# A change to a kernel

A Trainium2 kernel in raw Bass. Each change is traced through the code before it is run; then its result is given, and at the end why.

## The inputs

The reference program's inputs, by name, type and shape:

~~~text
L0_attn_x: float32 [8, 1024, 128]
L0_attn_W_in: float32 [512, 128]
L0_attn_conv_w: float32 [256, 4]
L0_attn_conv_b: float32 [256]
L0_attn_W_x: float32 [96, 256]
L0_attn_W_dt: float32 [256, 64]
L0_attn_b_dt: float32 [256]
L0_attn_A_log: float32 [256, 16]
L0_attn_Dp: float32 [256]
L0_attn_W_out: float32 [128, 256]
L0_ffn_Wqkv: float32 [384, 128]
L0_ffn_bqkv: float32 [384]
L0_ffn_Wo: float32 [128, 128]
L0_ffn_bo: float32 [128]
L0_ffn_g1: float32 [128]
L0_ffn_be1: float32 [128]
L0_ffn_g2: float32 [128]
L0_ffn_be2: float32 [128]
L0_ffn_Wg: float32 [8, 128]
L0_ffn_W1: float32 [8, 128, 512]
L0_ffn_b1: float32 [8, 512]
L0_ffn_W2: float32 [8, 512, 128]
L0_ffn_b2: float32 [8, 128]
~~~

## The kernel

This version passes the check below. Parts that the changes do not touch are left out, as marked.

~~~python
from contextlib import ExitStack
import concourse.bass as bass
from concourse import mybir
ALU = mybir.AluOpType
ACT = mybir.ActivationFunctionType
AX = mybir.AxisListType
F32 = mybir.dt.float32
BF16 = mybir.dt.bfloat16
I32 = mybir.dt.int32
P = 128
SEQS, LENGTH, D = 8, 1024, 128
DI, NST, RANK, TAPS = 256, 16, 64, 4
HEADS, HD, EXPERTS, DF = 4, 32, 8, 512
# ... lines 14 to 16 left out
STEPS = SEQS * LENGTH // HALF
CH = DI // P
TT = HALF // P
# ... lines 20 to 24 left out
POS = BLK // SEQS
CAP = SEQS * LENGTH + P
# ... lines 27 to 30 left out
def group_rows(x1):
    v = x1.rearrange("(h s q l w) d -> h q l s (w d)", h=2, s=SEQS, q=GROUPS // 2, w=GT)
    return [v[j // (GROUPS // 2), j % (GROUPS // 2)] for j in range(GROUPS)]
def mamba(nc, sem, carrier, banks, pairs, sel, ident, half_neg, x, xt, w_in_t, conv_rows, per_channel, w_x_t, w_dt_t, w_out_t, x1, c_rows, rs, late_loads, s_late,
          biases, bias_parts, biases_in, bias_chain, w, arena, front, S, v_rows):
    ctx = ExitStack()
    def sb(name, shape, dt=F32):
        return ctx.enter_context(nc.sbuf_tensor(name, shape, dt))
    with ctx:
# ... lines 40 to 52 left out
        w_dt = sb("w_dt", [P, DI])
        aneg = sb("aneg", [P, CH, NST])
        w_out = sb("w_out", [P, CH, D])
# ... lines 56 to 62 stand in the diff
        dbc = sb("dbc", [P, HALF])
        sp = front["xT"].rearrange("p (c l) -> p c l", c=CH)
        def both(first, second):
            return [first.rearrange("p (a b) -> p a b", a=second.shape[1]), second[:, :, :]]
# ... lines 67 to 75 left out
        hstate = sb("hstate", [P, (STEPS + SEQS) * NST * CH])
        abuf = sb("abuf", [P, RING, CH, HALF])
        at = 2 * 4 * ROW
        hbuf = arena[:, at:at + RING * CH * HALF].rearrange("p (r c l) -> p r c l", r=RING, c=CH)
        at += RING * CH * HALF
        crep = arena[:, at:at + RING * HALF].rearrange("p (r l) -> p r l", r=RING)
        cm = sb("cm", [P, CM_RING, CH, HALF])
# ... lines 83 to 89 stand in the diff
        x1t = front["x1t"][:, :, :]
        quarters = arena[:, :].rearrange("p (a x) -> p a x", a=4)
        s_win = sem("w_in_loaded")
# ... lines 93 to 101 left out
        s_rows = [sem(f"x_rows_loaded{i}") for i in range(4)]
        s_xt = [sem(f"xT_loaded{i}") for i in range(2)]
        s_fstat = sem("front_stats")
        s_frstd = sem("front_rstd")
        s_avg = sem("w_in_averaged_rstd_spread_and_turned")
        s_rst = sem("rstd_turned_copied")
        s_rs = sem("rstd_stored")
# ... lines 109 to 120 left out
        s_dt = sem("dt_projected")
        s_sp = sem("softplus_exp_and_log")
        s_delta = sem("delta_ready")
        s_u = sem("u_ready")
        s_ut_mm = sem("u_turned")
        s_ut = sem("u_turned_copied")
# ... lines 127 to 142 left out
        s_xres = sem("xres_loaded")
        s_x1 = sem("x1_ready")
        s_x1st = S["x1_stored"]
        block = ctx.enter_context(nc.Block())
        x_t = x.rearrange("(g t p) d -> g p t d", t=TT, p=P)
# ... lines 148 to 155 stand in the diff
            return (g if isinstance(g, int) else g.guaranteed_mod_val) % 2
        def past(g, n):
            return not isinstance(g, int) or g >= n
        def has(g):
            return not isinstance(g, int) or 0 <= g < STEPS
        PRODUCT = (0, 4, 8, 12, 14)
        DIAGONAL = tuple(n for n in range(0, NST, 2) if n not in PRODUCT)
        PE_MADE = CH * (NST - len(PRODUCT))
        def made(g, n):
            g, n = (g - 1, n + NST) if n < 0 else (g, n)
            return PE_MADE * g + CH * (n - sum(p < n for p in PRODUCT))
        def ring_of(g, n):
            return (parity(g) * len(DIAGONAL) + DIAGONAL.index(n)) % 2
        def two_before(g, n):
            i = DIAGONAL.index(n) - 2
            return made(g, DIAGONAL[i]) if i >= 0 else made(g, DIAGONAL[i] - NST)
        def bank_xc(f, c):
            return ps_y[c] if isinstance(f, int) and f == 1 else (m1, m0)[c]
# ... lines 174 to 186 stand in the diff
            def load(dst, src, done):
                sp_.dma_start(dst, src).then_inc(done, 16)
            def load_rows(i, first, last):
                sp_.dma_start(xrows[:, first:last, :, :], x_t[first:last].rearrange("g p t d -> p g t d")).then_inc(s_rows[i], 16)
            def load_first_xT(f):
                sp_.dma_start(xf[:, f, :], xt_t[f]).then_inc(s_xt[f], 16)
# ... lines 193 to 199 stand in the diff
                   .then_inc(s_xt[0], 16)
            def store_rstd(part):
                sp_.wait_ge(s_rst, part + 1)
                sp_.sem_inc(carrier, 1)
                for t in range(TT):
                    sp_.dma_start(rs[part * SEQS:(part + 1) * SEQS, BORDER + t * P:BORDER + (t + 1) * P],
                                  rsT[part][t * BLK + part * SEQS:t * BLK + (part + 1) * SEQS, :]).then_inc(s_rs, 16)
# ... lines 207 to 215 stand in the diff
                sp_.wait_ge(s_x1, t + 1)
                sp_.sem_inc(carrier, 1)
                sp_.dma_start(x1_t[bass.ds(t, 1)].rearrange("o p t d -> (o p) t d"), x1t[:, :, :]).then_inc(s_x1st, 16)
# ... lines 219 to 235 left out
            def clear_kz(j):
                zeros = hstate[:, 0:SEQS * NST * CH]
                sp_.dma_start(quarters[:, j, 0:TT * HEADS * P].rearrange("p (r z) -> p r z", z=SEQS * NST * CH),
                              zeros.unsqueeze(1).broadcast_to([P, TT * HEADS * P // (SEQS * NST * CH), SEQS * NST * CH]))\
# ... lines 240 to 257 left out
            def step(g):
                for n in range(NST):
                    load_c(g, n)
                    if isinstance(g, int) and g == STEPS - 1:
# ... lines 262 to 270 stand in the diff
                        store_x1(g - 2)
                    if n == 7 and has(g + 1):
                        store_c(g + 1)
                    if n == 9 and past(g, 1):
                        load_residual(g - 1)
            load(w_in[:, :], w_in_t, s_win)
            load_rows(0, 0, 1)
# ... lines 278 to 281 left out
            load(w_x[:, :, BROW:P], w_x_t[:, RANK:].rearrange("(c p) r -> p c r", p=P), s_w)
            load(w_dt[0:RANK + 1, :], w_dt_t, s_w)
            load_rows(1, 1, 2)
# ... lines 285 to 299 stand in the diff
            sp_.sem_inc(carrier, 1)
            sp_.dma_start(v_rows[0].rearrange("(i p) d -> p i d", p=P),
                          front["vs"].rearrange("p (a i d) -> p a i d", a=2, i=TT)[:, 0]).then_inc(S["v_stored"], 16)
# ... lines 303 to 310 left out
        def _(pe):
# ... lines 312 to 316 left out
                mm.then_inc(s_avg, 1)
            def turn_rstd(part):
                pe.wait_ge(s_frstd, 2 * part + 6)
# ... lines 320 to 333 stand in the diff
                        pe.wait_ge(s_x1, f - 2)
                for k in taps:
                    mm = pe.matmul(bank_xc(f, c)[:, :], w_tap[:, k, c * P:(c + 1) * P], xnT[:, parity(f), k:k + HALF],
# ... lines 337 to 339 left out
            def z_turned(g):
                if isinstance(g, int) and g == STEPS - 1:
                    pe.wait_ge(s_ut, STEPS)
                    pe.wait_ge(s_x1, STEPS - 2)
                if not past(g, 1):
                    pe.wait_ge(s_ut, 1)
                for half in range(2):
                    if past(g, 1) and has(g + 1):
# ... lines 348 to 369 left out
            def f_dt(f, c):
                if c == 0:
                    pe.wait_ge(s_split, f + 1)
                else:
                    pe.wait_ge(s_bt, f + 1)
                pe.matmul((m1, m0)[c][:, :], w_dt[0:RANK + 1, c * P:(c + 1) * P], dbc[0:RANK + 1, :],
                          start=True, stop=True).then_inc(s_dt, 1)
            def turn_u(f):
                pe.wait_ge(s_u, f + 1)
                for j in range(TT):
                    for c in range(CH):
                        mm = pe.transpose((m1, m0)[j // 2][:, (j % 2 * CH + c) * P:(j % 2 * CH + c + 1) * P],
                                          u[parity(f)][:, c, j * P:(j + 1) * P], ident[:, :])
                mm.then_inc(s_ut_mm, 1)
            def state_in(g, n):
# ... lines 385 to 387 left out
                if isinstance(g, int) and (g, n) == (0, 1):
                    pe.wait_ge(s_rst, 1)
                if n in PRODUCT:
# ... lines 391 to 398 left out
                if n in DIAGONAL:
                    pe.wait_ge(s_diag, g * len(DIAGONAL) + DIAGONAL.index(n) + 1)
# ... lines 401 to 424 left out
            def sum_state(g, n):
                pe.wait_ge(s_cm, g * NST + n + 1)
                for j in range(TT):
                    for c in range(CH):
                        mm = pe.matmul(ps_y[j // 2][:, (j % 2 * CH + c) * P:(j % 2 * CH + c + 1) * P],
                                       cm[:, n % CM_RING, c, j * P:(j + 1) * P], ident[:, :], is_transpose=True,
# ... lines 431 to 438 left out
            def t_project(t):
                pe.wait_ge(s_yg, t + 1)
                if has(t + 2):
                    pe.wait_ge(s_ut, t + 3)
                elif has(t + 1):
                    pe.wait_ge(s_z, 2 * STEPS)
                else:
                    pe.wait_ge(s_x1, t)
                for j in range(TT):
                    for c in range(CH):
                        mm = pe.matmul(m0[:, j * P:(j + 1) * P], yg[:, c, j * P:(j + 1) * P], w_out[:, c, :],
# ... lines 450 to 465 left out
            def project_second(part):
                made, done = (("xT_copied", "q_projected"), ("q_copied", "k_projected"))[part]
                pe.wait_ge(S[made], 2)
                pe.matmul(m1[:, :], w["wqk"][:, part * D:(part + 1) * D], front["xT"][:, HALF:2 * HALF],
                          start=True, stop=True).then_inc(S[done], 1)
# ... lines 471 to 492 left out
            def step(g):
                for n in range(NST):
                    if isinstance(g, int) and g == STEPS - 1:
                        ahead(n)
                    if n < NST - 1:
                        state_in(g, n + 1)
                    elif has(g + 1):
                        state_in(g + 1, 0)
                    if n == 0:
                        if past(g, 1):
                            sum_state(g - 1, NST - 3)
                        z_turned(g)
                    if n == 1 and past(g, 1):
                        sum_state(g - 1, NST - 2)
# ... lines 507 to 513 stand in the diff
                    if n == 4 and has(g + 1):
                        turn_b(g + 1)
                        f_dt(g + 1, 0)
                    if n == 6 and has(g + 1):
                        f_dt(g + 1, 1)
                    if n == 9 and has(g + 1):
                        turn_u(g + 1)
                    if n == 11 and past(g, 1):
                        t_project(g - 1)
                    if n == 6:
                        sum_skip(g)
                    for i in SUMS[n]:
                        sum_state(g, i)
                    if has(g + 2):
                        for c, k in CONV[n]:
                            f_xc(g + 2, c, (k,))
# ... lines 530 to 538 left out
            f_xc(0, 1, range(TAPS))
            pe.wait_ge(s_w, 16 * 3)
            f_dbc(0)
            turn_b(0)
# ... lines 543 to 554 stand in the diff
            fold_w1(0)
            fold_w1(1)
            sum_state(STEPS - 1, NST - 1)
# ... lines 558 to 566 left out
        def _(act):
# ... lines 568 to 571 left out
            def f_root(i, first, last):
                act.wait_ge(s_fstat, stats_done(last - 1))
                if i == 0:
                    act.wait_ge(s_consts, 1)
                root(rstd[:, :, first:last], mv[:, first:last, :, 1].rearrange("p f t -> p t f"), s_frstd, i)
            def t_root(t):
                act.wait_ge(s_tstat, t + 1)
                if past(t, 1):
                    act.wait_ge(s_x1, t)
                root(trstd[:, :], tsq[:, :], s_trstd, t)
            def copy_rsT(part):
                act.wait_ge(s_avg, part + 4)
                act.activation(rsT[part], (ps_bx[2], m0)[part][:, 0:P], ACT.Copy).then_inc(s_rst, 1)
            def f_xc(f):
                if past(f, 2):
                    act.wait_ge(s_u, f - 1)
                    act.wait_ge(s_dbc, f - 1)
                for c in range(CH):
# ... lines 590 to 606 left out
            def f_split(f):
                act.wait_ge(s_dbc, f + 1)
                if past(f, 1):
                    act.wait_ge(s_crows, 16 * f)
                    act.wait_ge(s_dt, 2 * f)
                act.activation(dbc[:, :], m1[:, :], ACT.Identity, bias=ident[:, RANK:RANK + 1]).then_inc(s_split, 1)
            def f_bT(f):
                act.wait_ge(s_bt_mm, f + 1)
                if past(f, 2):
                    act.wait_ge(s_diag, (f - 1) * len(DIAGONAL))
                    act.wait_ge(s_ub, (f - 1) * (NST // 2))
                    act.wait_ge(s_brep, (f - 1) * len(PRODUCT))
# ... lines 619 to 621 left out
            def f_softplus(f):
                if past(f, 1):
                    act.wait_ge(s_delta, f)
                act.wait_ge(s_dt, 2 * f + 2)
# ... lines 626 to 628 left out
            def f_uT(f):
# ... lines 630 to 632 left out
                act.activation(uT[parity(f)][:, :, :], m_pair[:, :, :].rearrange("p h (j d) -> p (h j) d", j=2),
                               ACT.Copy).then_inc(s_ut, 1)
            def decay(g, n):
                k = g * NST + n
                if n == 0:
                    act.wait_ge(s_delta, g + 1)
# ... lines 639 to 644 left out
            def scaled(g, n):
                if n == 1:
                    act.wait_ge(s_bt, g + 1)
                    act.wait_ge(s_ut, g + 1)
# ... lines 649 to 652 left out
                                       scale=bT[:, parity(g), j, n:n + 1])
                i.then_inc(s_ub, 1)
            def t_copy(t):
                act.wait_ge(s_yb, t + 1)
# ... lines 657 to 663 stand in the diff
                if past(t, 1):
                    act.wait_ge(s_trstd, 2 * t)
                for j in range(TT):
                    i = act.activation(yg[:, 0, j * P:(j + 1) * P], m0[:, j * P:(j + 1) * P], ACT.Square, scale=D ** -0.5, accum_out=tsq[:, j:j + 1])
                i.then_inc(s_tstat, 1)
            def norm_ahead(j):
                act.wait_ge(S["b_rstd"], 2 * j + 2)
                if j == 0:
                    act.wait_ge(s_bu, (STEPS - 1) * len(PRODUCT))
# ... lines 673 to 692 left out
            def ahead(n):
# ... lines 694 to 697 left out
                if n == 15:
                    act.wait_ge(S["b_transposed"], 2)
                    act.wait_ge(s_delta, STEPS)
                    act.activation(front["xT"][:, HALF:2 * HALF], m1[:, :], ACT.Copy).then_inc(S["xT_copied"], 1)
                if n == 6:
                    act.wait_ge(S["b_transposed"], 1)
                    act.wait_ge(s_delta, STEPS)
# ... lines 705 to 713 left out
            def step(g):
                for n in range(NST):
                    if isinstance(g, int) and g == STEPS - 1:
                        ahead(n)
                    if n < NST - 1:
# ... lines 719 to 727 stand in the diff
                            f_xc(g + 1)
                        skip(g)
                        z_gate(g)
                        act.preload_act_table_set(LN_SET)
                    if n % 2 == 1 and n < NST - 1:
                        scaled(g, n + 2)
                    elif n % 2 == 1 and has(g + 1):
                        scaled(g + 1, 1)
                    if n == 4 and has(g + 1):
                        f_split(g + 1)
                    if n == 5 and past(g, 1):
                        t_copy(g - 1)
                    if n == 6 and has(g + 1):
                        f_bT(g + 1)
                    if n == 7 and has(g + 1):
                        f_softplus(g + 1)
                    if n == 11 and has(g + 1):
                        f_uT(g + 1)
                    if n == 12 and past(g, 1):
                        t_squares(g - 1)
                        t_root(g - 1)
            act.preload_act_table_set(LN_SET)
            f_root(0, 0, 1)
            act.wait_ge(s_wchan, 16)
            act.activation(aneg[:, :, :], alog, ACT.Exp).then_inc(s_aneg, 1)
            f_root(1, 1, 2)
            f_xc(0)
            act.preload_act_table_set(LN_SET)
            f_split(0)
            f_bT(0)
            act.wait_ge(s_aneg, 1)
# ... lines 759 to 770 stand in the diff
            t_squares(STEPS - 1)
            t_root(STEPS - 1)
        @block.vector
        def _(dve):
            def norm_stats(src, st, mean_var, s_bn, count):
                for t in range(TT):
                    i = dve.bn_stats(st[:, t, :], src(t))
                i.then_inc(s_bn, 1)
                dve.wait_ge(s_bn, 2 * count + 1)
                dve.sem_inc(carrier, 1)
# ... lines 781 to 794 stand in the diff
                for k, (f, t) in enumerate(tiles):
                    s = dve.bn_aggr(mv[:, f, t, :], stat[:, k, :])
                s.then_inc(s_fstat, 1)
# ... lines 798 to 801 left out
            def f_delta(f):
# ... lines 803 to 806 left out
                dve.scalar_tensor_tensor(out=delta[parity(f)][:, :, :], in0=sp[:, :, :], scalar=LINEAR_FROM,
                                         in1=m_pair[:, :, :], op0=ALU.min, op1=ALU.max).then_inc(s_delta, 1)
            def first_u():
                dve.wait_ge(s_delta, 1)
                dve.wait_ge(s_xc, 2)
                dve.tensor_tensor(u[0][:, :, :], delta[0][:, :, :], xc[0][:, :, :], ALU.mult).then_inc(s_u, 1)
            def scan(g, n):
                k = g * NST + n
                dve.wait_ge(s_a, k + 1)
                if past(k, RING):
# ... lines 817 to 828 stand in the diff
                        dve.wait_ge(s_bx, made(g, n) + c + 1)
                    dve.tensor_tensor_scan(hbuf[:, n % RING, c, :], abuf[:, n % RING, c, :], ps_bx[n % 2 * CH + c][:, :],
                                           hstate[:, bass.ds(g * (NST * CH) + n * CH + c, 1)],
                                           ALU.mult, ALU.add).then_inc(s_scan, 1)
            def input_product(g, n):
                if n == 0:
                    dve.wait_ge(s_u, g + 1)
                dve.wait_ge(s_brep, g * len(PRODUCT) + PRODUCT.index(n) + 1)
                if past(g, 1) or n >= 4:
                    dve.wait_ge(s_scan, 2 * (g * NST + n - 2) + 2)
                dve.tensor_tensor(bx_even[:, :, :], u[parity(g)][:, :, :], bx_even[:, 1:2, :].broadcast_to([P, CH, HALF]),
                                  ALU.mult).then_inc(s_bu, 1)
            def gate(t):
                dve.wait_ge(s_y, (t + 1) * NST)
                dve.wait_ge(s_z, 2 * t + 2)
                if past(t, 1):
                    dve.wait_ge(s_yb, t)
                dve.tensor_tensor(ygT[:, :, :], y_pair[:, :, :].rearrange("p h (j d) -> p (h j) d", j=2),
# ... lines 847 to 853 stand in the diff
                    i = dve.scalar_tensor_tensor(out=x1t[:, j, :], in0=m0[:, j * P:(j + 1) * P], scalar=trstd[:, j:j + 1],
                                                 in1=xres[:, j, :], op0=ALU.mult, op1=ALU.add)
                i.then_inc(s_x1, 1)
            def stats_ahead(j):
# ... lines 858 to 860 left out
                norm_stats(lambda i: front["xg"][:, (j * TT + i) * D:(j * TT + i + 1) * D], front["stat"], front["mv"],
# ... lines 862 to 892 left out
            def step(g):
                for n in range(NST):
                    if isinstance(g, int) and g == STEPS - 1:
                        ahead(n)
                    if n >= 1:
# ... lines 898 to 905 stand in the diff
                        f_delta(g + 1)
                    if n == 13 and past(g, 1):
                        t_add(g - 1)
            def split_biases():
                bres = ygT[0:EXPERTS, :, :].rearrange("p t d -> p (t d)")[:, 0:DF]
                bmid = x1t[0:EXPERTS, :, :].rearrange("p t d -> p (t d)")[:, 0:DF // 2].bitcast(BF16)
                first, parts = biases[:, 0:DF], bias_parts[:, 0:DF]
                dve.memset(bias_parts[:, :], 0.0)
                dve.tensor_scalar(first, first, 1.0 / D, None, ALU.mult).then_inc(bias_chain, 1)
                dve.wait_ge(bias_chain, 1)
                dve.tensor_copy(parts[0:EXPERTS, :], first).then_inc(bias_chain, 1)
                dve.wait_ge(bias_chain, 2)
                dve.tensor_tensor(bres, first, parts[0:EXPERTS, :], ALU.subtract).then_inc(bias_chain, 1)
                dve.wait_ge(bias_chain, 3)
                dve.tensor_copy(bmid, bres).then_inc(bias_chain, 1)
                dve.tensor_copy(parts[32:32 + EXPERTS, :], bres).then_inc(bias_chain, 1)
                dve.wait_ge(bias_chain, 5)
                dve.tensor_tensor(parts[64:64 + EXPERTS, :], bres, bmid, ALU.subtract).then_inc(bias_chain, 1)
            dve.memset(w_x[:, :, RANK:BROW], 0.0)
            dve.memset(hstate[:, 0:SEQS * NST * CH], 0.0)
            dve.memset(half_neg[:, :], -0.5)
            dve.memset(eps[:, :], EPS)
# ... lines 928 to 934 stand in the diff
            dve.wait_ge(s_wconv, 16)
# ... lines 936 to 942 stand in the diff
            dve.tensor_scalar(w_mean[:, :], w_mean[:, :], 1.0 / D, None, ALU.mult).then_inc(s_wout, 1)
# ... lines 944 to 956 stand in the diff
            gate(STEPS - 1)
            for e in range(2, 6):
                fold_w1(e)
# ... lines 960 to 963 left out
        def _(pool):
            def f_u(f):
                pool.wait_ge(s_delta, f + 1)
                if past(f, 2):
                    pool.wait_ge(s_bu, (f - 1) * len(PRODUCT))
# ... lines 969 to 975 left out
            def diagonal(g, n):
# ... lines 977 to 979 left out
                if past(g, 1) or DIAGONAL.index(n) >= 2:
# ... lines 981 to 986 left out
            def product(g, n):
                k = g * NST + n
                pool.wait_ge(s_scan, 2 * k + 2)
# ... lines 990 to 996 stand in the diff
            def save(g, n):
                pool.tensor_copy(hstate[:, bass.ds((g + SEQS) * (NST * CH) + (n - 1) * CH, 2 * CH)],
                                 hbuf[:, (n - 1) % RING:n % RING + 1, :, HALF - 1].rearrange("p n c -> p (n c)"))\
                    .then_inc(s_save, 1)
            def select(part):
                pool.wait_ge(s_sel0, 3 + part)
                pool.affine_select(out=sel[:, :, :], in_=sel[:, :, :], compare_op=ALU.not_equal, fill=1.0,
                                   base=-32 * part, pattern=[[-1, EXPERTS], [0, P]],
# ... lines 1005 to 1013 left out
            def masks():
# ... lines 1015 to 1018 left out
                v = mask_l[:, :].rearrange("p (b m l) -> p b m l", m=POS, l=SEQS)
                pool.affine_select(out=v, in_=v, compare_op=ALU.not_equal, fill=1.0, base=0,
                                   pattern=[[0, BLKS], [-1, POS], [0, SEQS]], channel_multiplier=1)\
                    .then_inc(S["masks_made"], 1)
                v = mask_r[:, :, :].rearrange("p h (m l) -> p h m l", l=SEQS)
                pool.affine_select(out=v, in_=v, compare_op=ALU.not_equal, fill=0.0, base=0,
                                   pattern=[[0, GT * HEADS], [-1, POS], [0, SEQS]], channel_multiplier=1)\
# ... lines 1026 to 1031 left out
            def step(g):
                for n in range(NST):
                    if isinstance(g, int) and g == STEPS - 1:
                        ahead(n)
                    if n + 4 in DIAGONAL:
                        diagonal(g, n + 4)
                    if n + 4 - NST in DIAGONAL and has(g + 1):
                        diagonal(g + 1, n + 4 - NST)
                    if n >= 1:
                        product(g, n - 1)
                    elif past(g, 1):
                        product(g - 1, NST - 1)
                    if n % 2 == 0 and n >= 2:
                        save(g, n - 1)
                    elif n == 0 and past(g, 1):
                        save(g - 1, NST - 1)
                    if n == 4 and has(g + 2):
                        normed(g + 2)
                    if n == 8 and has(g + 1):
                        f_u(g + 1)
# ... lines 1052 to 1059 left out
            select(2)
            for n in DIAGONAL:
                if n < 4:
# ... lines 1063 to 1069 stand in the diff
            for j in range(2):
                pool.memset(quarters[:, 2 + j, 0:TT * BLKS * P], 0.0).then_inc(S["cleared"], 1)
QUADS = 18
# ... lines 1073 to 1078 left out
def attention(nc, sem, carrier, banks, pairs, sel, ident, half_neg, w, shared, x1, v_rows, routed, expert_loads, sb, arena, front, S):
# ... lines 1080 to 1087 left out
    before = sb("before", [P, P], BF16)
# ... lines 1089 to 1091 left out
    stat, mv, rstd, shift = (front[n] for n in ("stat", "mv", "rstd", "shift"))
# ... lines 1093 to 1139 left out
    part_ = sb("part", [P, EXPERTS])
# ... lines 1141 to 1144 left out
    first = sb("first", [P, 1])
# ... lines 1146 to 1148 left out
    done = sb("tiles_done", [P, EXPERTS + 1])
    after = sb("place_after_done", [P, 1])
# ... lines 1151 to 1161 left out
    def wide(pair):
        return pair[:, :, 0:2 * WIDE].rearrange("p h (i d) -> p h i d", i=2)
    def later(s, q, made):
        return [j for j in due(s, q) if j >= made]
    def sync(sp):
# ... lines 1167 to 1207 left out
        def load_pads(q):
# ... lines 1209 to 1213 left out
            _, end = nc.values_load_multi_w_load_instructions(
# ... lines 1215 to 1237 left out
    def tensor(pe):
# ... lines 1239 to 1326 left out
        def fold_gate(part):
            if part == 0:
# ... lines 1329 to 1343 left out
        def early_table(part):
            if part == 0:
                pe.wait_ge(S["carried"], 3 * EARLY_GROUPS)
                pe.matmul(a2[:, 2 * P:2 * P + EXPERTS], ones[:, :], cum_h[:, :], start=True, stop=True).then_inc(S["table_summed"], 1)
            elif part == 1:
# ... lines 1349 to 1358 left out
        def late_table(part):
            if part == 0:
                pe.wait_ge(S["carried"], 3 * GROUPS)
                pe.matmul(a2[:, 0:EXPERTS], ones[:, :], cum_h[:, :], start=True, stop=True).then_inc(S["table_summed"], 1)
            elif part == 1:
# ... lines 1364 to 1492 left out
    def vector(dve):
        def stats(src, st, mean_var, s_bn, j):
            for i in range(GT):
                b = dve.bn_stats(st[:, i, :], src(i))
# ... lines 1497 to 1513 left out
        def b_stats(j):
            dve.wait_ge(S[f"xg_loaded{j % 2}"], 16 * (j // 2 + 1))
            dve.wait_ge(S["b_rstd"], roots(j))
            stats(lambda i: xg[:, j % 2, i, :], stat, mv, S["b_stats"], j)
# ... lines 1518 to 1624 left out
        def fold_gate(part):
            if part == 0:
# ... lines 1627 to 1647 left out
        def clear_small():
            dve.memset(done[:, EXPERTS:], 0.0)
# ... lines 1650 to 1654 left out
        def early_table(part):
            chain = S["early_chain"]
            if part == 0:
                dve.wait_ge(S["table_summed"], 1)
                dve.tensor_scalar(more[:, :], a2[:, 2 * P:2 * P + EXPERTS], full128, None, ALU.is_ge).then_inc(chain, 1)
            elif part == 1:
# ... lines 1661 to 1673 left out
            elif part == 2:
                dve.wait_ge(chain, 5)
                dve.tensor_tensor(trow[:, :], at, tfirst[:, :], ALU.subtract)
                dve.tensor_scalar(first[:, :], te[:, :], float(CAP), None, ALU.mult)
                dve.tensor_tensor(done[:, 0:EXPERTS], over[:, :], early[:, :], ALU.min)
                dve.tensor_scalar(cols[:, 0:1], te[:, :], float(EXPERTS - 1), None, ALU.min).then_inc(chain, 1)
                dve.wait_ge(chain, 6)
                dve.tensor_tensor(after[:, :], at, done[:, 0:1], ALU.add).then_inc(chain, 1)
                dve.tensor_scalar(trow[:, :], trow[:, :], float(P), None, ALU.mult).then_inc(chain, 1)
                dve.wait_ge(chain, 8)
                dve.tensor_tensor(cols[:, 1:2], trow[:, :], first[:, :], ALU.add).then_inc(chain, 1)
# ... lines 1685 to 1689 left out
        def late_table(part):
            chain = S["table_chain"]
            tiles = ps_s[:, 0:EXPERTS]
            if part == 0:
# ... lines 1694 to 1698 left out
            elif part == 1:
                dve.wait_ge(S["table_summed"], 5)
                dve.tensor_tensor(rest[:, :], tiles, done[:, 0:EXPERTS], ALU.subtract)
                dve.tensor_tensor(weight[:, :], tiles, done[:, 1:EXPERTS + 1], ALU.subtract).then_inc(chain, 1)
# ... lines 1703 to 1711 left out
            elif part == 2:
# ... lines 1713 to 1715 left out
                dve.tensor_scalar(first[:, :], te[:, :], float(CAP), None, ALU.mult)
                dve.tensor_scalar(cols[:, 0:1], te[:, :], float(EXPERTS - 1), None, ALU.min).then_inc(chain, 1)
                dve.wait_ge(chain, 8)
                dve.scalar_tensor_tensor(out=cols[:, 1:2], in0=trow[:, :], scalar=live[:, 0:1], in1=first[:, :],
# ... lines 1720 to 1821 left out
def experts(nc, sem, banks, sel, ident, half_neg, w, shared, carrier, routed, out, sb, arena, R):
# ... lines 1823 to 1850 left out
    S = {n: sem("D_" + n) for n in names.split()}
    s_rows = [sem(f"D_rows_loaded{i}") for i in range(4)]
# ... lines 1853 to 1859 left out
    def quad_of(table, q, engine, top):
        _, four = nc.values_load_multi_w_load_instructions(
            shared["tiles"][0:1, table, 4 * q:4 * q + 4], engines=[engine], min_val=0, max_val=top,
            skip_runtime_bounds_check_because="the table is clamped to this range where it is made")
        return four
    def sync(sp):
        def load_rows(q):
            if q == 0:
                sp.wait_ge(R["early_chain"], EARLY_STEPS)
                for i in range(4):
                    sp.wait_ge(R[f"rows_scattered{i}"], 16 * 4 * len(range(i, EARLY_GROUPS, 4)))
                    sp.sem_inc(carrier, 1)
            if 4 * q == EARLY_TILES:
                sp.wait_ge(R["table_chain"], TABLE_STEPS)
                sp.wait_ge(R["pad_scattered"], 16 * (EXPERTS + 1))
                sp.sem_inc(carrier, 1)
                for i in range(4):
                    sp.wait_ge(R[f"rows_scattered{i}"], 16 * 4 * GROUPS // 4)
                    sp.sem_inc(carrier, 1)
            first = quad_of(1, q, mybir.EngineType.SP, EXPERTS * CAP)
            if q < 4:
                sp.wait_ge(R["scores"], GROUPS - 1 + q // 2)
                sp.sem_inc(carrier, 1)
            elif q < RINGS:
                sp.wait_ge(R["values_summed"], GROUPS - 3 + q // 2)
                sp.sem_inc(carrier, 1)
            else:
                sp.wait_ge(S["res_ready"], 2 * (q - RINGS + 1))
                sp.sem_inc(carrier, 1)
            for i in range(tiles_of(q)):
                sp.dma_start(rows[:, q % RINGS, i, :], routed[bass.ds(first[i], P), :])\
                  .then_inc(S[f"w1_loaded{i}"] if q == 0 else s_rows[q % 4], 16)
# ... lines 1892 to 1905 left out
        def slot(s):
            if s == -4:
                load_w1(0)
                load_rows(0)
                for t in range(1, W1_RING):
                    load_w1(t)
            for t in tile(s, -2):
                if t >= W1_RING:
                    load_w1(t)
                if t % 4 == (3 if t == EARLY_TILES - 1 else 1) and t // 4 + 1 < QUADS and t != EARLY_TILES - 3:
                    load_rows(t // 4 + 1)
            if s == TILES + 19:
                for i in range(2):
                    sp.wait_ge(S[f"out_scattered{i}"], 16 * sum(tiles_of(q) for q in range(i, QUADS, 2)))
        return slot
    def tensor(pe):
        e = []
        def turn_y(t):
# ... lines 1924 to 1926 left out
            elif i == 0:
                pe.wait_ge(s_rows[q % 4], 16 * sum(tiles_of(r) for r in range(q % 4 or 4, q + 1, 4)))
# ... lines 1929 to 2034 left out
    def vector(dve):
        def stats(src, stat, mv, s_bn, at, s_used, q):
            for i in range(tiles_of(q)):
                b = dve.bn_stats(stat[:, i, :], src(i))
# ... lines 2039 to 2043 left out
            for i in range(tiles_of(q)):
                b = dve.bn_aggr(mv[:, i, :], stat[:, i, :])
# ... lines 2046 to 2052 left out
        def scale_rows(q):
# ... lines 2054 to 2057 left out
            else:
                dve.wait_ge(s_rows[q % 4], 16 * sum(tiles_of(r) for r in range(q % 4 or 4, q + 1, 4)))
# ... lines 2060 to 2116 left out
    def gpsimd(pool):
        def scatter(q):
            pool.wait_ge(S["res_ready"], 2 * q + 2)
            pool.sem_inc(carrier, 1)
            for i in range(tiles_of(q)):
                pool.indirect_dma_start(
                    out=out[:, :], out_offset=bass.IndirectOffsetOnAxis(ap=tokens[:, q % 2, i:i + 1], axis=0),
                    in_=res[:, q % 2, i, :], in_offset=None, bounds_check=SEQS * LENGTH - 1,
# ... lines 2125 to 2130 left out
def build(nc, x, xt, w_in_t, conv_rows, per_channel, w_x_t, w_dt_t, w_out_t, wqkv_t, bqk, wo_t, wo_rows, wg_t, rows, biases, norm1, w1, w2,
          consts, ids, out):
    x1 = nc.dram_tensor("x1_rows", [SEQS * LENGTH, D], F32, kind="Internal").ap()
# ... lines 2134 to 2137 left out
    with ExitStack() as ctx:
        def sb(name, shape, dt=F32):
            return ctx.enter_context(nc.sbuf_tensor(name, shape, dt))
# ... lines 2141 to 2168 left out
        front.update(x1t=sb("x1t", [P, GT, D]), stat=sb("b_stat", [P, GT, 6]), mv=sb("b_mv", [P, GT, 2]), mask_l=sb("mask_l", [POS, P], BF16),
                     mask_r=sb("mask_r", [POS, GT * HEADS, BLK], BF16))
        carrier = sem("waits_carried")
# ... lines 2172 to 2181 left out
        S = {n: sem("B_" + n) for n in names.split()}
# ... lines 2183 to 2191 left out
        def _(sp):
# ... lines 2193 to 2197 left out
        def _(pe):
# ... lines 2199 to 2203 left out
        def _(act):
# ... lines 2205 to 2209 left out
        def _(dve):
# ... lines 2211 to 2215 left out
        def _(pool):
# ... lines 2217 to 2222 left out
def kernel(**inputs):
# ... lines 2224 to 2226 left out
    a = {k: np.asarray(v) for k, v in inputs.items()}
# ... lines 2228 to 2235 left out
    consts = np.concatenate([cols[name] for name, _ in TABLE], 1).astype(np.float32)
    ids = p[:, None] % SEQS * LENGTH + p[:, None] // SEQS * GT + np.arange(GROUPS * GT)[None, :] // GT * (GT * P // SEQS) + np.arange(GROUPS * GT)[None, :] % GT
    ids = np.concatenate([ids, np.full((P, 1), 1 << 20)], 1).astype(np.int32)
    padded = np.concatenate([np.zeros((SEQS, TAPS - 1, D), np.float32), a["L0_attn_x"]], 1).transpose(0, 2, 1)
    arrays = {
        "x": a["L0_attn_x"].reshape(SEQS, 2, HALF, D).transpose(1, 0, 2, 3).reshape(-1, D),
# ... lines 2242 to 2262 left out
    arrays = {"in_" + k: lay(v) for k, v in arrays.items()}
    args = [nc.dram_tensor(k, v.shape, mybir.dt.from_np(v.dtype), kind="ExternalInput").ap() for k, v in arrays.items()]
    out = nc.dram_tensor("out", [SEQS * LENGTH, D], F32, kind="ExternalOutput").ap()
    build(nc, *args, out)
    r = run_bass_kernel_spmd(nc, [arrays], core_ids=[0])
    return r.results[0]["out"].reshape(SEQS, LENGTH, D)
~~~

## The check

Each version is built for the chip and then run in the instruction-level simulator with its race detector on. The run must end, and the outputs must be finite and agree with the reference within bounds. A version can fail by a data race, a semaphore race, a deadlock, NaN or inf, wrong values, a read of memory that it has not written, or a refusal by the build. The simulator fills memory that was never written with NaN and refuses most reads of bytes that still belong to an earlier tile. The race detector takes semaphore waits and drains, with what follows from them, as order. Queue order serves between TensorE's matmuls and transposes, except in the row-tile case below; on another engine it does not order a compute instruction's write after an earlier compute instruction's read, whatever the distance. It also counts as data races, when nothing orders them, two engines on one PSUM bank and 32-partition quadrant, reads included; two matmuls from different row tiles of one tiling mode into one bank and quadrant; and two Pool instructions in which different Q7 cores both read or both write the same 16 partitions, the cores being counted from each operand's start partition. A wait on an engine's compute instruction covers its earlier compute instructions. Most reads of SBUF or PSUM bytes last written under another tensor's name are refused, padding included.

## Change 1, to the kernel above

~~~diff
--- before.py
+++ after.py
@@ -56,7 +56,7 @@
         w_mean = sb("w_mean", [P, CH])
         eps = sb("eps", [P, TT])
         xf = sb("xT_and_rstd", [P, 2, TAPS - 1 + HALF])
-        stat = sb("stat", [P, (SEQS - 2) * TT, 6])
+        stat = sb("stat", [P, 3 * TT, 6])
         mv = sb("mv", [P, STEPS, TT, 2])
         rstd = sb("rstd", [P, TT, BLK])
         xnT = sb("xnT", [P, 2, TAPS - 1 + HALF])
@@ -83,7 +83,7 @@
         ygT = sb("ygT", [P, TT, DI])
         yg = sb("yg", [P, CH, HALF])
         rsT = [yg[:, c, 0:P] for c in range(CH)]
-        xrows = cm[:, :, :, :].rearrange("p r c l -> p (r c l)").rearrange("p (f t d) -> p f t d", t=TT, d=D)
+        xrows = cm[:, 0:SEQS // 2, :, :].rearrange("p r c l -> p (r c l)").rearrange("p (f t d) -> p f t d", t=TT, d=D)
         tsq = sb("tsq", [P, TT])
         trstd = sb("trstd", [P, TT])
         xres = sb("xres", [P, TT, D])
@@ -148,8 +148,14 @@
         xt_t = xt.rearrange("(g p) l -> g p l", p=P)
         LATE_STATS = SEQS
         BORDER = TAPS - 1
+        FIRST_ROWS = ((0, 1), (1, 2), (2, 5), (5, LATE_STATS))
+        LATE_AT = {(0, 6): 8, (0, 10): 9, (0, 14): 10, (1, 3): 11, (1, 8): 12, (2, 3): 13, (2, 8): 14, (3, 3): 15}
+        LATE_LOADS = {(0, 5): 8, (0, 8): 9, (0, 12): 10, (0, 15): 11, (1, 5): 12, (1, 15): 13, (2, 5): 14, (2, 15): 15}
+        LATE_STEP = {f: g for (g, _), f in LATE_AT.items()}
         def stats_done(f):
-            return 2 * (f + 1) if f < 2 else 6 + 2 * max(f - LATE_STATS + 1, 0)
+            return 2 * (1 + [f < last for _, last in FIRST_ROWS].index(True)) if f < LATE_STATS else 2 * (f - LATE_STATS + 5)
+        def residual_loaded(t):
+            return 16 * (t + 1 + sum(g <= t + 1 for g, _ in LATE_AT))
         x1_t = x1.rearrange("(g t p) d -> g p t d", t=TT, p=P)
         first_rows = group_rows(x1)
         def parity(g):
@@ -174,13 +180,8 @@
         SUMS = ((), (), (), (), (), (), (0,), (1, 2), (3, 4), (5,), (6, 7), (8,), (9,), (10,), (11,), (12,))
         CONV = ((), (), (), (), (), (), (), (), (), (), ((0, 0),), (), ((0, 1), (0, 2)), ((0, 3),),
                 ((1, 0), (1, 1)), ((1, 2), (1, 3)))
-        def run_steps(step, engine):
-            for g in range(3):
-                step(g)
-            with engine.Fori(0, (STEPS - 6) // 2) as pair:
-                step(pair * 2 + 3)
-                step(pair * 2 + 4)
-            for g in range(STEPS - 3, STEPS):
+        def run_steps(step):
+            for g in range(STEPS):
                 step(g)
         @block.sync
         def _(sp_):
@@ -193,7 +194,7 @@
             def load_xT(f):
                 sp_.wait_ge(s_xnT, f)
                 sp_.sem_inc(carrier, 1)
-                sp_.wait_ge(s_rs, 16 * (10 if past(f, 4) else 6))
+                sp_.wait_ge(s_rs, 16 * (10 if f >= LATE_STATS else 6))
                 sp_.sem_inc(carrier, 1)
                 sp_.dma_start(xf[:, 0, :], xt_t[bass.ds(f, 1)].rearrange("o p l -> (o p) l")).then_inc(s_xt[0], 16)
                 sp_.dma_start(xf[:, 1, :], rs[bass.ds(f, 1), :].rearrange("o l -> (o l)").partition_broadcast(P))\
@@ -207,9 +208,21 @@
                 if part == 0:
                     last = (TT - 1) * BLK
                     sp_.dma_start(rs[SEQS:2 * SEQS, 0:BORDER], rsT[0][last:last + SEQS, P - BORDER:P]).then_inc(s_rs, 16)
+            def load_late_rows(f):
+                if f > LATE_STATS:
+                    sp_.wait_ge(s_fstat, stats_done(f - 1))
+                    sp_.sem_inc(carrier, 1)
+                done = max(LATE_STEP[f] - 1, 0)
+                if done:
+                    sp_.wait_ge(s_x1, done)
+                    sp_.sem_inc(carrier, 1)
+                sp_.dma_start(xres[:, :, :], x_t[f]).then_inc(s_xres, 16)
             def load_residual(t):
                 if past(t, 1):
                     sp_.wait_ge(s_x1, t)
+                    sp_.sem_inc(carrier, 1)
+                if t <= 2:
+                    sp_.wait_ge(s_fstat, stats_done((12, 14, 15)[t]))
                     sp_.sem_inc(carrier, 1)
                 sp_.dma_start(xres[:, :, :], x_t[bass.ds(t, 1)].rearrange("o p t d -> (o p) t d")).then_inc(s_xres, 16)
             def store_x1(t):
@@ -262,9 +275,14 @@
                         ahead(n)
                     if n == 8 and has(g + 3):
                         load_xT(g + 3)
-                    if n == 14 and not past(g, 1):
+                    if (g, n) in LATE_LOADS:
+                        load_late_rows(LATE_LOADS[g, n])
+                    if (g, n) == (0, 3):
+                        store_rstd(0)
+                        load_xT(2)
+                    if (g, n) == (3, 12):
                         store_rstd(1)
-                    if n == 3 and not past(g, 1):
+                    if n == 4 and not past(g, 1):
                         for dst, src in late_loads:
                             sp_.dma_start(dst, src).then_inc(s_late, 16)
                     if n == 4 and past(g, 2):
@@ -285,15 +303,13 @@
             load_first_xT(1)
             load(w_out[:, :, :], w_out_t.rearrange("(c p) d -> p c d", p=P), s_wo)
             load(biases[:, :], biases_in, s_wo)
-            load_rows(2, 2, LATE_STATS)
-            load_rows(3, LATE_STATS, STEPS)
+            load_rows(2, 2, 5)
+            load_rows(3, 5, LATE_STATS)
             sp_.wait_ge(s_consts, 1)
             sp_.sem_inc(carrier, 1)
             load(rs[0:SEQS, 0:BORDER], hstate[0:SEQS, 0:BORDER], s_rs)
             store_c(0)
-            store_rstd(0)
-            load_xT(2)
-            run_steps(step, sp_)
+            run_steps(step)
             store_x1(STEPS - 2)
             load_residual(STEPS - 1)
             sp_.wait_ge(S["v_copied"], 1)
@@ -320,14 +336,13 @@
                 if part == 0:
                     pe.wait_ge(s_xnT, 2)
                 else:
-                    pe.wait_ge(s_ut, 2)
+                    pe.wait_ge(s_dt, 10)
+                    pe.wait_ge(s_delta, 5)
                 pe.transpose((ps_bx[2], m0)[part][:, 0:P], rstd[:, :, :].rearrange("p t f -> p (t f)"), ident[:, :])\
                   .then_inc(s_avg, 1)
             def f_xc(f, c, taps):
                 if taps[0] == 0:
                     pe.wait_ge(s_xnT, f + 1)
-                    if isinstance(f, int) and (f, c) == (2, 1):
-                        pe.wait_ge(s_rst, 2)
                     if past(f, 2):
                         pe.wait_ge(s_ut, f)
                     if c == 1 and past(f, 3):
@@ -507,7 +522,7 @@
                         sum_state(g - 1, NST - 1)
                     if n == 2 and has(g + 1):
                         f_dbc(g + 1)
-                    if n == 12 and not past(g, 1):
+                    if (g, n) == (3, 8):
                         turn_rstd(1)
                     if n == 4 and past(g, 1):
                         turn_y(g - 1)
@@ -543,12 +558,12 @@
             f_dt(0, 0)
             f_dt(0, 1)
             state_in(0, 0)
-            turn_rstd(0)
             f_xc(1, 0, range(TAPS))
             f_xc(1, 1, (0, 1))
+            turn_rstd(0)
             turn_u(0)
             f_xc(1, 1, (2, 3))
-            run_steps(step, pe)
+            run_steps(step)
             project_second(0)
             sum_state(STEPS - 1, NST - 3)
             sum_state(STEPS - 1, NST - 2)
@@ -657,7 +672,7 @@
                 if past(t, 1):
                     act.wait_ge(s_om, t)
                 else:
-                    act.wait_ge(s_rs, 16 * 10)
+                    act.wait_ge(s_rs, 16 * 6)
                 act.activation(yg[:, :, :], y_pair[:, :, :], ACT.Copy).then_inc(s_yg, 1)
             def t_squares(t):
                 act.wait_ge(s_om, t + 1)
@@ -719,9 +734,9 @@
                         decay(g, n + 1)
                     elif has(g + 1):
                         decay(g + 1, 0)
-                    if n == 11 and not past(g, 1):
+                    if (g, n) == (3, 7):
                         f_root(3, LATE_STATS, STEPS)
-                    if n == 13 and not past(g, 1):
+                    if (g, n) == (3, 9):
                         copy_rsT(1)
                     if n == 1:
                         if has(g + 1):
@@ -759,12 +774,12 @@
             act.activation(aneg[:, :, :], aneg[:, :, :], ACT.Copy, scale=-1.0).then_inc(s_aneg, 1)
             f_softplus(0)
             act.wait_ge(s_aneg, 2)
+            f_root(2, 2, LATE_STATS)
             decay(0, 0)
-            f_root(2, 2, LATE_STATS)
             copy_rsT(0)
             f_uT(0)
             scaled(0, 1)
-            run_steps(step, act)
+            run_steps(step)
             copy_second_q()
             t_copy(STEPS - 1)
             copy_k(1)
@@ -781,14 +796,17 @@
                 for t in range(TT):
                     i = dve.bn_aggr(mean_var[:, t, :], st[:, t, :])
                 i.then_inc(s_bn, 1)
-            def f_stats(i, first, last):
-                dve.wait_ge(s_rows[i], 16)
+            def f_stats(first, last):
+                if first < LATE_STATS:
+                    dve.wait_ge(s_rows[FIRST_ROWS.index((first, last))], 16)
+                else:
+                    dve.wait_ge(s_xres, 16 * (first - LATE_STATS + 1 + max(LATE_STEP[first] - 1, 0)))
                 if first >= 1:
                     dve.wait_ge(s_fstat, stats_done(first - 1))
                     dve.sem_inc(carrier, 1)
                 tiles = [(f, t) for f in range(first, last) for t in range(TT)]
                 for k, (f, t) in enumerate(tiles):
-                    s = dve.bn_stats(stat[:, k, :], xrows[:, f, t, :])
+                    s = dve.bn_stats(stat[:, k, :], xrows[:, f, t, :] if f < LATE_STATS else xres[:, t, :])
                 s.then_inc(s_fstat, 1)
                 dve.wait_ge(s_fstat, stats_done(last - 1) - 1)
                 dve.sem_inc(carrier, 1)
@@ -817,12 +835,7 @@
                     dve.wait_ge(s_cm, k - RING + 1)
                     if n % 2 == 0:
                         dve.wait_ge(s_save, g * (NST // 2) + (n - RING) // 2 + 1)
-                for i, c in enumerate((range(CH), reversed(range(CH)))[(n + 2) % NST in PRODUCT]):
-                    if i == 1 and (n + 1) % NST in PRODUCT:
-                        if n < NST - 1:
-                            input_product(g, n + 1)
-                        elif has(g + 1):
-                            input_product(g + 1, 0)
+                for c in (range(CH), reversed(range(CH)))[(n + 2) % NST in PRODUCT]:
                     if n in PRODUCT:
                         dve.wait_ge(s_bu, g * len(PRODUCT) + PRODUCT.index(n) + 1)
                     else:
@@ -847,7 +860,7 @@
                                   zsT[:, parity(t), :, :], ALU.mult).then_inc(s_gate, 1)
             def t_add(t):
                 dve.wait_ge(s_trstd, 2 * t + 2)
-                dve.wait_ge(s_xres, 16 * (t + 1))
+                dve.wait_ge(s_xres, residual_loaded(t))
                 if past(t, 1):
                     dve.wait_ge(s_x1st, 16 * t)
                 for j in range(TT):
@@ -898,8 +911,10 @@
                         scan(g, n - 1)
                     elif past(g, 1):
                         scan(g - 1, NST - 1)
-                    if not past(g, 1) and 1 <= n <= STEPS - LATE_STATS:
-                        f_stats(3, LATE_STATS + n - 1, LATE_STATS + n)
+                    if n in PRODUCT:
+                        input_product(g, n)
+                    if (g, n) in LATE_AT:
+                        f_stats(LATE_AT[g, n], LATE_AT[g, n] + 1)
                     if n == 3 and past(g, 1):
                         gate(g - 1)
                     if n == 8 and has(g + 1):
@@ -928,7 +943,7 @@
             dve.memset(xnT[:, :, 0:BORDER], 0.0)
             dve.memset(rstd[:, :, :], 0.0)
             dve.memset(avg[:, :], 1.0 / D).then_inc(s_consts, 1)
-            f_stats(0, 0, 1)
+            f_stats(0, 1)
             dve.wait_ge(s_avg, 1)
             dve.tensor_tensor(w_in[:, :], w_in[:, :], m0[:, :], ALU.subtract).then_inc(s_wc, 1)
             dve.wait_ge(s_wc, 1)
@@ -936,7 +951,7 @@
             dve.tensor_tensor(w_tap[:, :, :], cw_rows[:, :, :],
                               w_in[:, 0:DI].unsqueeze(1).broadcast_to([P, TAPS, DI]), ALU.mult).then_inc(s_wc, 1)
             first_xnT(0)
-            f_stats(1, 1, 2)
+            f_stats(1, 2)
             dve.wait_ge(s_wo, 32)
             dve.tensor_reduce(w_mean[:, :], w_out[:, :, :], AX.X, ALU.add).then_inc(s_wout, 1)
             dve.wait_ge(s_wout, 1)
@@ -944,13 +959,13 @@
             dve.wait_ge(s_wout, 2)
             dve.tensor_tensor(w_out[:, :, :], w_out[:, :, :], w_mean[:, :].unsqueeze(2).broadcast_to([P, CH, D]),
                               ALU.subtract).then_inc(s_wout, 1)
+            split_biases()
             first_xnT(1)
-            split_biases()
-            f_stats(2, 2, LATE_STATS)
+            f_stats(2, 5)
+            f_stats(5, LATE_STATS)
             f_delta(0)
             first_u()
-            input_product(0, 0)
-            run_steps(step, dve)
+            run_steps(step)
             scan(STEPS - 1, NST - 1)
             fold_w1(0)
             fold_w1(1)
@@ -990,7 +1005,7 @@
                 pool.wait_ge(s_crep[n % RING], 16 * (g * (NST // RING) + n // RING + 1))
                 if past(k, CM_RING):
                     pool.wait_ge(s_y, k - CM_RING + 1)
-                else:
+                elif 2 * n < LATE_STATS:
                     pool.wait_ge(s_fstat, stats_done(2 * n + 1))
                 c = crep[:, n % RING, :].unsqueeze(1).broadcast_to([P, CH, HALF])
                 pool.tensor_tensor(cm[:, n % CM_RING, :, :], hbuf[:, n % RING, :, :], c, ALU.mult).then_inc(s_cm, 1)
@@ -1063,7 +1078,7 @@
                     diagonal(0, n)
             masks()
             pool.wait_ge(s_sel0, 6)
-            run_steps(step, pool)
+            run_steps(step)
             product(STEPS - 1, NST - 1)
             pool.wait_ge(s_cm, STEPS * NST)
             pool.wait_ge(s_save, STEPS * NST // 2 - 1)
~~~

### Trace

1. Hunks in order.
 - `stat` shrinks to 3*TT = 12 tiles.
 - `xrows` covers only cm slots 0 to 3.
 - `stats_done` changes; `LATE_AT`, `LATE_LOADS` and `residual_loaded` are added.
 - `run_steps` is fully unrolled.
 - `load_xT` chooses its s_rs threshold by LATE_STATS.
 - `load_late_rows` puts late rows into `xres`; `load_residual` gains s_fstat waits.
 - Sync moves `store_rstd(0)` to (0,3) and `store_rstd(1)` to (3,12).
 - The row loads are split as 2..5 and 5..8.
 - PE: `turn_rstd(1)` moves to (3,8) with new waits; the `s_rst, 2` wait in `f_xc` goes; `turn_rstd(0)` shifts.
 - ACT: `t_copy(0)` waits 96 instead of 160; `f_root(3)` and `copy_rsT(1)` move to (3,7) and (3,9); `f_root(2)` precedes `decay(0, 0)`.
 - DVE: `f_stats` takes late rows from `xres`; `input_product` leaves `scan`; `split_biases` moves.
 - Pool: the cm wait is limited to n < 4.

2. Shapes. STEPS = 16, TT = 4, CH = 2, HALF = 512. Four cm slots hold 4*1024 = 4096 floats, which is 8 row groups of 512. The largest `f_stats` span is 3 groups, so 12 tiles fill `stat` exactly. Slot n of cm overlays groups 2n and 2n+1, and `elif 2 * n < LATE_STATS` waits for n = 0..3. That closes the overlay.

3. Do the s_fstat values agree? `stats_done`: f=0 gives 2, 1 gives 4, 2..4 give 6, 5..7 give 8, 8 gives 10, 15 gives 24. Each `f_stats` call adds two (one after bn_stats, one after bn_aggr): four early calls reach 8, eight late ones reach 24. The call for group 8 waits 8 before rewriting `stat`. The counts agree.

4. Can xres deadlock or be miscounted? Group 8 is loaded at (0,5) and awaited as 16 at (0,6). Group 12, loaded at (1,5), is awaited as 16*5 = 80 at (1,8). `load_residual(0)` waits `stats_done(12)` = 18; `t_add(0)` waits 16*(1+5) = 96. Group 13 waits s_x1 >= 1, then is awaited as 16*(6+1) = 112. Group 15 waits s_x1 >= 2 at (2,15), and is awaited as 16*(8+2) = 160 at (3,3). `t_add(2)` waits 16*(3+8) = 176. Each load follows the reader of the previous contents, so neither a cycle nor an early pass shows up.

5. `input_product(g, n)` now runs after `scan(g, n - 1)`. Its wait is for scan n-2, already issued, and `scan(g, n)` follows one iteration later with its s_bu wait. No inversion on DVE.

6. Startup: `turn_rstd(0)` on PE precedes `turn_u(0)`, and ACT does `copy_rsT(0)` before `f_uT(0)`. `f_root(2)` needs s_fstat 8; DVE makes that before `f_delta(0)`, which needs only `f_softplus(0)`, issued earlier on ACT. No cycle. `turn_rstd(0)` uses ps_bx[2], and `state_in(0, 1)` waits `s_rst, 1`.

7. Now `turn_rstd(1)` at PE (3,8). It writes m0[:, 0:P] after `s_dt >= 10` and `s_delta >= 5`. f_dt(4,1) at (3,6) brings s_dt to 10, and f_delta(4) at DVE (3,8) brings s_delta to 5, after it and softplus(4) have read m_pair. So the write into m0 is safe against earlier readers. The DVE side needs scan(3,7), whose `state_in(3, 7)` was issued at PE (3,6): no deadlock.

8. Who writes m0 next, and is it held until `copy_rsT(1)` has read? Formerly `f_xc(2, 1)` held PE with `pe.wait_ge(s_rst, 2)`; that is deleted. At the new place the next m0 writer is `turn_u(4)`, at `n == 9 and has(g + 1)` in step 3. Its only wait is `pe.wait_ge(s_u, f + 1)`, that is 5, and its transposes with j = 2, 3 write `(m1, m0)[1]` = m0, columns 0..511. ACT reads m0[:, 0:P] in `copy_rsT(1)` at (3,9), gated by `s_avg >= 5`, which `turn_rstd(1)` raises.

9. Does some chain order the ACT read before `turn_u(4)`?
 - s_u 5 comes from Pool f_u(4) at (3,8), after product(3,7), which needs scan(3,7), whose decay ACT issued at (3,6). The delta it needs comes from softplus(4), at ACT (3,7). All precede `copy_rsT(1)` on ACT, so they cannot report its completion.
 - Before `turn_u(4)` PE issues state_in(3,9), sum_state(3,3), sum_state(3,4) and state_in(3,10). scaled(3,9) is made at ACT (3,7); diagonal 10 at Pool (3,6); cm(3,4) from scan(3,4); scan(3,8) uses decay(3,8), made at ACT (3,7).
 - The first later ACT product PE needs is scaled(3,11), issued after the copy at ACT (3,9), but its consumer state_in(3,11) is at PE (3,10), after `turn_u(4)`.
 Parts of `state_in` and `f_u` are left out; among the printed waits none names s_rst any more. The pair is unordered: PE writes the bank and the same bytes that ACT reads. The Trainium skill's PSUM page states that a TensorE write and a ScalarE read of one bank and quadrant at once is a collision.

10. Is the destination of `copy_rsT(1)` still free? `rsT[1]` is `yg[:, 1, 0:P]`. At step 0 nothing used yg. At step 3, `t_copy(2)` at ACT (3,5) fills all of yg, and PE `t_project(2)` at (3,11) reads `yg[:, c, j * P:(j + 1) * P]`, with c=1, j=0 among them. `copy_rsT(1)` at (3,9) overwrites precisely that block between the two. Group 2 would be projected from turned rstd, finite but wrong, on the natural schedule.

11. The DMA side: `store_rstd(1)` at (3,12) reads yg[:, 1, 0:P]. `t_copy(3)` at ACT (4,5) rewrites yg after only `act.wait_ge(s_om, t)`, 3. The old 16*10 wait became 16*6 and applies to t = 0. s_rs 160 is awaited first by `load_xT(8)` at sync (5,8). The store's own count, s_rs 160, is thus not awaited before this write.

12. Weighing. No cycle or space growth was found, and bookkeeping through step 2 agrees. At (3,9) the race on m0 between `turn_u(4)` and `copy_rsT(1)` is met first, and it does not depend on timing for a detector based on waits. The wrong projection for group 2 comes after it. The forecast is a data race.

Verdict before the run: it fails with a data race (chance of passing: 4 in 100).

### Result

The version failed with a data race.

~~~text
PsumBankConflict: PSUM bank conflict (core 0): PE WRITE(bank_pair3) and the earlier Activation READ(bank_pair3) both use PSUM bank 7, partitions 0-31, and nothing orders them: the earlier instruction is Activation instruction #311 and engine PE is only synchronized with Activation instructions through #306.
Prior Instruction I-7596 : ACT Activation wait:S[w_in_averaged_rstd_spread_and_turned]>=5 out=[dt.float32@yg_set+512:[[1024, 128], [1, 128]]] in=[dt.float32@bank_pair3_set+512:[[1024, 128], [1, 128]], 0, 1, 0] func=ActivationFunctionType.Copy  update:S[rstd_turned_copied]++1
Current Instruction I-2524 :  PE Matmult out=[dt.float32@bank_pair3_set+512:[[1024, 128], [1, 128]]] in=[dt.float32@ident_set:[[128, 128], [1, 128]], dt.float32@xn_or_u_set+256:[[1024, 128], [1, 128]]] start_tensor_calc=True stop_tensor_calc=True is_transpose=True tile_size=(128, 128) tile_position=(0, 0) 
~~~

## Trying a fix

Steps 8 and 9 found it: Activation #311, waiting `rstd_turned_copied`'s producer count 5, is `copy_rsT(1)`; the unordered PE write to bank 7 is `turn_u(4)`, synchronized only through #306. The repair needs that wait, and a destination outside `yg`, which also cures step 10.

~~~diff
--- before.py
+++ after.py
@@ -83,5 +83,5 @@
         ygT = sb("ygT", [P, TT, DI])
         yg = sb("yg", [P, CH, HALF])
-        rsT = [yg[:, c, 0:P] for c in range(CH)]
+        rsT = [yg[:, 0, 0:P], rstd[:, :, :].rearrange("p t f -> p (t f)")]
         xrows = cm[:, 0:SEQS // 2, :, :].rearrange("p r c l -> p (r c l)").rearrange("p (f t d) -> p f t d", t=TT, d=D)
         tsq = sb("tsq", [P, TT])
@@ -392,4 +392,6 @@
             def turn_u(f):
                 pe.wait_ge(s_u, f + 1)
+                if f == 4:
+                    pe.wait_ge(s_rst, 2)
                 for j in range(TT):
                     for c in range(CH):
~~~

The wait holds `turn_u(4)` until the copy has read m0; that copy's own wait is only for `turn_rstd(1)`, already issued, and the waits ahead of it on ACT need nothing that PE issues from `turn_u(4)` on, so no cycle appears. `rstd` has 128 columns, and its transpose finishes before `s_avg` reaches 5, so the copy may overwrite it; no space is added and `yg` stays whole. The risk is a left-out later reader of `rstd`, or an unrelated race in later steps. Both seem less likely than a pass. Chance of passing: 82 in 100.

The patched version passed the check.

The run confirms that the wait in `turn_u` and the new `rsT[1]` together pass; no run tested either hunk alone, and the patched version was not run on a chip. The patch cures the fault. In the cause as told before that run, the name of the count is wrong: count 5 belongs to `w_in_averaged_rstd_spread_and_turned`; #311 increments `rstd_turned_copied`. That `rstd` has 128 columns and no later reader rests partly on left-out lines.

## Why change 1 failed

In the kernel before the change, `f_xc(2, 1)` held PE with `pe.wait_ge(s_rst, 2)` before writing `m0`; the change deleted it. The rule, order by waits across engines, comes from the check and the message. A chip is exposed too: the PSUM page says a TensorE write and a ScalarE read of one bank and quadrant at once raise PSUM_COLLISION; without overlap in time, `turn_u(4)` could still overwrite the values first.

The trace in hindsight. The forecast was right. Steps 8 and 9 decided it, naming both instructions.

Step 9 is false at "among the printed waits none names s_rst any more": `state_in` still has `pe.wait_ge(s_rst, 1)` and `store_rstd` waits `part + 1`; none on PE asks for 2. It also leans on left-out parts of `state_in` and `f_u`, which the message settles.

Step 11 is false at "after only `act.wait_ge(s_om, t)`": `t_copy` also waits `act.wait_ge(s_yb, t + 1)`, 4 here.

Step 10 is false at "At step 0 nothing used yg": `rsT[0]`, filled by `copy_rsT(0)` and read by `store_rstd(0)`, is `yg[:, 0, 0:P]`; the block of `rsT[1]` was free then, and the rest of the step stands.

No message shows the fault of step 10. Step 10's overwrite follows from the code: `t_project(2)` waits `s_ut` >= 5, made on ACT after the copy. The patched version does not have it, since its `rsT[1]` lies in `rstd`, outside `yg`.

To carry over. When a change moves a PSUM write and its copy-out, or drops a wait on that copy, find the next access by another engine to that bank and quadrant at the new place, and the wait or chain of waits that orders it after the copy. Check likewise who uses the copy's destination by then.
